# A change to a kernel

A Trainium2 kernel in raw Bass. Each change is traced through the code before it is run; then its result is given, and at the end why.

## The inputs

The reference program's inputs, by name, type and shape:

~~~text
L0_attn_x: float32 [2, 4096, 256]
L0_attn_weight_qkv: float32 [256, 768]
L0_attn_out_w: float32 [256, 256]
L0_attn_out_b: float32 [256]
L0_ffn_w1: float32 [1024, 256]
L0_ffn_b1: float32 [1024]
L0_ffn_w2: float32 [256, 1024]
L0_ffn_b2: float32 [256]
L1_attn_ln_gamma: float32 [256]
L1_attn_ln_beta: float32 [256]
L1_attn_W_up: float32 [256, 256]
L1_attn_b_up: float32 [256]
L1_attn_conv_w: float32 [128, 1, 3]
L1_attn_conv_b: float32 [128]
L1_attn_W_delta: float32 [128, 128]
L1_attn_b_delta: float32 [128]
L1_attn_W_B: float32 [128, 64]
L1_attn_W_C: float32 [128, 64]
L1_attn_A_log: float32 [128, 64]
L1_attn_D: float32 [128]
L1_attn_W_down: float32 [128, 256]
L1_attn_b_down: float32 [256]
L1_ffn_gate_w: float32 [16, 256]
L1_ffn_Wg: float32 [16, 512, 256]
L1_ffn_Wu: float32 [16, 512, 256]
L1_ffn_Wd: float32 [16, 256, 512]
L1_ffn_Ws_g: float32 [512, 256]
L1_ffn_Ws_u: float32 [512, 256]
L1_ffn_Ws_d: float32 [256, 512]
~~~

## The kernel

This version passes the check below. Parts that the changes do not touch are left out, as marked.

~~~python
from contextlib import ExitStack
import concourse.bass as bass
from concourse import mybir
F32 = mybir.dt.float32
F32R = mybir.dt.float32r
F16 = mybir.dt.float16
I32 = mybir.dt.int32
U32 = mybir.dt.uint32
ALU = mybir.AluOpType
ACT = mybir.ActivationFunctionType
AX_X = mybir.AxisListType.X
P = 128
BATCH = 2
SEQ = 4096
TOKENS = BATCH * SEQ
D = 256
DC = D // P
GROUP = 512
GT = GROUP // P
GROUPS = SEQ // GROUP
# ... lines 21 to 26 left out
    def wait_ge(self, sem, value):
        if value > self.passed.get(sem.name, 0):
            self.engine.wait_ge(sem, self.base.get(sem.name, 0) + value)
            self.passed[sem.name] = value
    def count_on(self, sem, base):
        self.base[sem.name], self.passed[sem.name] = base, 0
class Stage:
    def __init__(self, nc, ctx, sems, name):
        self.nc, self.ctx, self.sems, self.name = nc, ctx, sems, name
    def sb(self, name, shape, dtype=F32):
        return self.ctx.enter_context(self.nc.sbuf_tensor(f"{name}_sb", shape, dtype))
    def ring(self, name, n, shape, dtype=F32):
        return [self.sb(f"{name}{i}", shape, dtype) for i in range(n)]
    def ps(self, name, shape):
        return self.ctx.enter_context(self.nc.psum_tensor(name, shape, F32))
    def sem(self, name):
        return self.sems.enter_context(self.nc.semaphore(f"{self.name}_{name}"))
    def sem_ring(self, name, n):
        return [self.sem(f"{name}{i}") for i in range(n)]
# ... lines 46 to 53 left out
def merge(main, ahead):
    for _ in main:
        if ahead is not None and next(ahead, "end") == "end":
            ahead = None
    if ahead is not None:
# ... lines 59 to 68 left out
def along(main, side):
    for _ in main:
        if side is not None:
# ... lines 72 to 76 left out
class Constants(Stage):
    def __init__(self, nc, ctx, sems):
        super().__init__(nc, ctx, sems, "consts")
# ... lines 80 to 91 left out
class Fence:
    def __init__(self, nc, sems):
        self.sem = sems.enter_context(nc.semaphore("stage_end"))
# ... lines 95 to 102 left out
class LayerNorm(Stage):
    def __init__(self, nc, ctx, sems, name):
        super().__init__(nc, ctx, sems, name)
        self.stats = self.sb(f"{name}_stats", [P, GT, 6])
        self.moments = self.sb(f"{name}_moments", [P, GT, 2])
        self.rstd = self.sb(f"{name}_rstd", [P, 2, GT])
        self.s_stats = self.sem("stats")
        self.s_moments = self.sem("moments")
        self.s_eps = self.sem("eps")
        self.s_rstd = self.sem("rstd")
        self.s_normed = self.sem("normed")
def norm_statistics_vector(e, w, k, src, call):
    n = len(src)
    w.wait_ge(k.s_normed, call * n)
    for j in range(n):
        e.bn_stats(k.stats[:, j, :], src[j]).then_inc(k.s_stats, 1)
        w.wait_ge(k.s_stats, call * n + j + 1)
        e.bn_aggr(k.moments[:, j, :], k.stats[:, j, :]).then_inc(k.s_moments, 1)
def norm_rstd_gpsimd(e, w, k, consts, n, call):
    w.wait_ge(k.s_moments, (call + 1) * n)
    e.tensor_scalar(k.rstd[:, 0, 0:n], k.moments[:, 0:n, 1], LN_EPS, None, ALU.add).then_inc(k.s_eps, 1)
    w.wait_ge(k.s_eps, call + 1)
    w.wait_ge(consts.ready, CONSTS_READY)
    e.tensor_tensor(k.rstd[:, 1, 0:n], k.rstd[:, 0, 0:n], consts.minus_half[:, 0:n], ALU.pow).then_inc(k.s_rstd, 1)
def norm_shift_gpsimd(e, w, k, n, call):
    e.tensor_scalar(k.shift[:, 0, 0:n], k.moments[:, 0:n, 0], -1.0, None, ALU.mult).then_inc(k.s_shift, 1)
    w.wait_ge(k.s_shift, 2 * call + 1)
    w.wait_ge(k.s_rstd, call + 1)
    e.tensor_tensor(k.shift[:, 1, 0:n], k.shift[:, 0, 0:n], k.rstd[:, 1, 0:n], ALU.mult).then_inc(k.s_shift, 1)
def norm_apply_vector(e, w, k, src, dst, call):
    w.wait_ge(k.s_rstd, call + 1)
    for j in range(len(src)):
        e.tensor_scalar(dst[j], src[j], k.moments[:, j, 0:1], k.rstd[:, 1, j:j + 1],
                        ALU.subtract, ALU.mult).then_inc(k.s_normed, 1)
class KeysValues(Stage):
    def __init__(self, nc, ctx, sems):
        super().__init__(nc, ctx, sems, "kv")
        self.k16 = self.sb("k_low", [P, SEQ], F32R)
        self.k_hi = self.sb("k_hi", [P, SEQ], F32R)
        self.k_lo = self.sb("k_lo", [P, SEQ], F32R)
        self.v = self.sb("v_low_hi_lo", [P, SEQ // P, 3 * P], F32R)
HID_BANKS = 3
X_BUFFERS = 3
G_BUFFERS = 4
SLOTS = FFN_LAG + 1
ALL_HID = 8 * GROUPS
LN_STATS_AT = (8, 9)
LN_RSTD_AT = 10
# ... lines 151 to 158 left out
KEEPS = 5
class Layer0Weights(Stage):
    def __init__(self, nc, ctx, sems, a):
        super().__init__(nc, ctx, sems, "w0")
# ... lines 163 to 181 left out
        self.s_alpha = self.sem("alpha1_alpha2")
    def raw_room(self, room, ffn):
        self.raw_w1T = room.sb("w1T_raw", [P, DC, self.hidden])
        self.raw_w2T = room.sb("w2T_raw", [P, self.hb, D])
        self.raw_qkv = room.sb("qkv_raw", [P, 3 * DC, D])
# ... lines 187 to 192 stand in the diff
        self.wv_low = flat[:, 3 * D:4 * D].rearrange("p (c n) -> p c n", c=DC)
QKV_AT = -GROUP_LEAD
LATER_AT = QKV_AT + 9
LOW_AT = -13
M_AT = -12
# ... lines 198 to 210 left out
        for half in range(2):
# ... lines 212 to 221 left out
def weights0_vector(e, w, k, ffn, n):
    m_bank, other_bank = ffn.out_bank(1, 0), ffn.out_bank(1, 1)
# ... lines 224 to 233 left out
        for half in range(2):
# ... lines 235 to 238 left out
    if n == M_OUT_AT:
# ... lines 240 to 242 left out
        e.scalar_tensor_tensor(k.m_lo[:, :, :], both(m_bank), float(D) ** -0.5, f32(k.m_hi[:, :, :]), ALU.mult, ALU.subtract).then_inc(k.s_products, 1)
# ... lines 244 to 246 left out
    if n == VO_OUT_AT:
# ... lines 248 to 250 left out
        e.tensor_tensor(k.vo_lo[:, :, :], both(m_bank), f32(k.vo_hi[:, :, :]), ALU.subtract).then_inc(k.s_products, 1)
# ... lines 252 to 261 left out
def weights0_tensor(e, w, k, consts, ffn, n):
    m_bank, other_bank = ffn.out_bank(1, 0), ffn.out_bank(1, 1)
# ... lines 264 to 279 left out
        w.wait_ge(k.s_later, 48)
        w.wait_ge(k.s_products, 2)
        product(k.wv_low, 2 * DC, k.raw_wo)
class Ffn0(Stage):
    def __init__(self, nc, ctx, sems):
# ... lines 285 to 299 stand in the diff
        self.s_xt_16 = self.sem("xt_16")
        self.s_xt_hi = self.sem("xt_hi")
        self.s_xt_lo = self.sem("xt_lo")
        self.s_kv = self.sem("kv")
        self.s_hid = self.sem("hidden")
        self.s_gelu = self.sem("gelu")
        self.s_h_hi = self.sem("h_hi")
        self.s_h_lo = self.sem("h_lo")
        self.s_out = self.sem("out")
# ... lines 309 to 314 stand in the diff
    first = b * GROUPS
    for n in range(-GROUP_LEAD, ALL_HID + GATES_AT + 1):
        if 0 <= n < ALL_HID:
            hidden(8 * first + n)
        if 0 <= n - FFN_LAG < ALL_HID:
            out(8 * first + n - FFN_LAG)
        for g in range(GROUPS):
            if 0 <= n - 8 * g + GROUP_LEAD < GROUP_LEAD:
                load(first + g, n - 8 * g + GROUP_LEAD)
            if 0 < n - 8 * g - 7 <= GATES_AT:
# ... lines 325 to 337 stand in the diff
                    k.g_out[G % G_BUFFERS][:, :, :]).then_inc(k.s_g_saved[G % G_BUFFERS], 16)
    def after(G, s):
        if s == GATES_AT and G % 2:
            save(G - 1)
            save(G)
    ffn0_order(b, nothing, nothing, load, after, lambda n: weights0_sync(e, w, wt, a, n))
def ffn0_landings(k, b):
    n = (b + 1) * GROUPS
# ... lines 346 to 371 stand in the diff
            w.wait_ge(k.s_hid, 8 * (G - 1))
            e.tensor_tensor(k.xt_lo[G % 2][:, :], k.turn_bank[:, :], f32(k.xt_hi[G % 2][:, :]), ALU.subtract).then_inc(k.s_xt_lo, 1)
        if s == TURN1_AT + 2:
            cols = slice(G % GROUPS * GROUP, (G % GROUPS + 1) * GROUP)
            w.wait_ge(k.s_xt_hi, 2 * G + 2)
            e.tensor_tensor(kv.k_lo[:, cols], k.turn_bank[:, :], f32(kv.k_hi[:, cols]), ALU.subtract).then_inc(k.s_xt_lo, 1)
    def lower(H):
        w.wait_ge(k.s_h_hi, H + 1)
        w.wait_ge(k.s_out, H - SLOTS + 1)
        e.tensor_tensor(k.h_lo[H % SLOTS][:, :], k.hid_banks[H % HID_BANKS][:, :], f32(k.h_hi[H % SLOTS][:, :]),
                        ALU.subtract).then_inc(k.s_h_lo, 1)
# ... lines 383 to 387 left out
    def after(G, s):
        i = part(SCALE_AT, s)
        if i is not None:
# ... lines 391 to 393 left out
            w.wait_ge(k.s_g_saved[G % G_BUFFERS], 16 * (G // G_BUFFERS))
            e.tensor_tensor(k.g_out[G % G_BUFFERS][:, 2 * i:2 * i + 2, :], k.out_bank(G, i)[:, :].rearrange("p (t d) -> p t d", t=2),
                            wt.alpha2[:, :].unsqueeze(1).broadcast_to([P, 2, D]), ALU.mult).then_inc(k.s_alpha, 1)
    ffn0_order(b, hidden, nothing, load, after, lambda n: weights0_vector(e, w, wt, k, n))
def ffn0_gpsimd(e, w, k, wt, kv, consts, b):
    def keep(G):
        g = G % GROUPS
        x, blocks = k.x[G % X_BUFFERS], slice(g * GT, (g + 1) * GT)
        low, high = kv.v[:, blocks, 0:P], kv.v[:, blocks, P:2 * P]
        w.wait_ge(k.ln.s_normed, GT * (G + 1))
        w.wait_ge(k.s_kv, KEEPS * G)
        e.tensor_scalar(k.x_16[:, :, :], x[:, :, 0:P], 1.0, 0.0, ALU.mult, ALU.add).then_inc(k.s_kv, 1)
        e.tensor_scalar(high, x[:, :, P:D], 1.0, 0.0, ALU.mult, ALU.add).then_inc(k.s_kv, 1)
        w.wait_ge(k.s_kv, KEEPS * G + 1)
        e.tensor_scalar(low, k.x_16[:, :, :], 1.0, 0.0, ALU.mult, ALU.add).then_inc(k.s_kv, 1)
# ... lines 409 to 415 stand in the diff
        if s == TURN0_AT + 2:
            cols = slice(G % GROUPS * GROUP, (G % GROUPS + 1) * GROUP)
            w.wait_ge(k.s_xt_16, G + 1)
            e.tensor_scalar(kv.k16[:, cols], k.xt_16[G % 2][:, :], 1.0, 0.0, ALU.mult, ALU.add).then_inc(k.s_kv, 1)
    def after(G, s):
        if s == BIAS_AT:
            g_out = k.g_out[G % G_BUFFERS][:, :, :]
            w.wait_ge(k.s_alpha, 2 * (G + 1))
            w.wait_ge(wt.s_later, 48)
            e.tensor_tensor(g_out, g_out, wt.b2[:, :].unsqueeze(1).broadcast_to([P, GT, D]), ALU.add).then_inc(k.s_bias, 1)
    ffn0_order(b, nothing, nothing, load, after, nothing)
def ffn0_tensor(e, w, k, wt, kv, consts, b):
    def load(G, s):
        if s not in (TURN0_AT, TURN1_AT):
            return
        c, x = (TURN0_AT, TURN1_AT).index(s), k.x[G % X_BUFFERS]
        w.wait_ge(k.ln.s_normed, GT * (G + 1))
# ... lines 433 to 436 left out
        turned.then_inc(k.s_turned, 1)
    def hidden(H):
        G, f = divmod(H, 8)
        g = G % GROUPS
        cols = slice(g * GROUP, (g + 1) * GROUP)
# ... lines 442 to 450 left out
        G, block = divmod(H, 8)
# ... lines 452 to 467 left out
def ffn0_scalar(e, w, k, wt, kv, b):
    def load(G, s):
        if s == TURN0_AT + 1:
            w.wait_ge(k.s_turned, 2 * G + 1)
            w.wait_ge(k.s_kv, KEEPS * (G - 1))
# ... lines 473 to 475 left out
        if s == TURN1_AT + 1:
            g = G % GROUPS
            w.wait_ge(k.s_turned, 2 * G + 2)
            e.activation(kv.k_hi[:, g * GROUP:(g + 1) * GROUP], k.turn_bank[:, :], ACT.Copy).then_inc(k.s_xt_hi, 1)
# ... lines 480 to 493 left out
    def gate(G):
        g_out = k.g_out[G % G_BUFFERS][:, :, :]
        w.wait_ge(k.s_bias, G + 1)
        e.activation(g_out, g_out, ACT.Silu).then_inc(k.s_gate, 1)
# ... lines 498 to 503 left out
KEY_CHUNKS = SEQ // KEYS
KEY_BLOCKS = KEYS // P
TILES = SEQ // P
STEPS = TILES * KEY_CHUNKS
class Attention(Stage):
    def __init__(self, nc, ctx, sems):
        super().__init__(nc, ctx, sems, "attn")
# ... lines 511 to 514 left out
        self.q_hi = self.ring("q_hi_b", 2, [P, DC, GROUP], F32R)
        self.q_lo = self.ring("q_lo_b", 2, [P, DC, GROUP], F32R)
# ... lines 517 to 526 left out
        self.ln = LayerNorm(nc, ctx, sems, "ln1")
# ... lines 528 to 535 left out
        self.s_turned = self.sem("turned")
# ... lines 537 to 551 left out
        self.s_x = self.sem_ring("x_moved", 2)
# ... lines 553 to 558 left out
        self.s_split = self.sem("split")
        self.s_w_saved = self.sem_ring("split_saved", 2)
        self.outputs, self.q_asked = 0, 0
EXPERTS = 16
WEIGHTS = 3 * (EXPERTS + 1)
def raw_weight(a, r):
    expert, kind = divmod(r, 3)
    name = ("WgT", "WuT", "WdT")[kind]
    ap = a[name][expert] if expert < EXPERTS else a[("Ws_gT", "Ws_uT", "Ws_dT")[kind]]
    return ap.rearrange("(c p) n -> p c n", p=P)
def attention_order(b, scores, running_max, exponentials, turn, values, accumulate, queries, residual):
    first, last = b * STEPS, (b + 1) * STEPS - 1
    for band in range(DC):
        queries(b * GROUPS, band)
    scores(first, 0)
    scores(first, 1)
    running_max(first)
    exponentials(first)
    pending = None
    for i in range(first, last + 1):
        t, c = divmod(i, KEY_CHUNKS)
        if t % TILES + GT < TILES:
# ... lines 581 to 594 left out
        if pending is not None:
            next(pending, None)
        values(i, 1)
        accumulate(i)
        if c == KEY_CHUNKS - 1:
            if pending is not None:
                finish(pending)
            pending = residual(t)
# ... lines 603 to 609 stand in the diff
        view = raw_weight(a, r)
        e.dma_start(k.w_raw[r % 2][:, :].rearrange("p (c n) -> p c n", c=view.shape[1]), view).then_inc(k.s_w_raw[r % 2], 16)
    def split_save(r):
        w.wait_ge(k.s_split, 4 * (r + 1))
        e.dma_start(w_dram[0][r], f32(k.w_hi[r % 2][:, :])).then_inc(k.s_w_saved[r % 2], 16)
        e.dma_start(w_dram[1][r], f32(k.w_lo[r % 2][:, :])).then_inc(k.s_w_saved[r % 2], 16)
    def residual(t):
        if t % TILES and t <= WEIGHTS:
            split_save(t - 1)
        if t < WEIGHTS:
            split_load(t)
        rows = slice(t * P, (t + 1) * P)
        x, s_x, n = k.x[t % 2], k.s_x[t % 2], t // 2
        w.wait_ge(s_x, 32 * n)
        w.wait_ge(k.ln.s_normed, t - 1)
        e.dma_start(x[:, :], x_dram[rows, :]).then_inc(s_x, 16)
        w.wait_ge(k.s_gated, t - 1)
        e.dma_start(k.g[t % 2][:, :], g_dram[rows, :]).then_inc(k.s_g[t % 2], 16)
        yield
        yield
        w.wait_ge(k.s_x1, t + 1)
        e.dma_start(x1_dram[rows, :], x[:, :]).then_inc(s_x, 16)
# ... lines 632 to 637 stand in the diff
def attention_landings(k, b):
    n = (b + 1) * TILES
    saved = min(n, WEIGHTS)
# ... lines 641 to 647 stand in the diff
        e.tensor_tensor(k.q_lo[G % 2][:, band, :], k.misc[:, :], f32(k.q_hi[G % 2][:, band, :]), ALU.subtract).then_inc(k.s_q_lo, 1)
    def running_max(i):
        t, c = divmod(i, KEY_CHUNKS)
        v = k.cols[t % 2]
        w.wait_ge(k.s_scored, 2 * (i + 1))
# ... lines 653 to 661 left out
    def turn(i, half):
# ... lines 663 to 665 left out
        e.tensor_tensor(k.pt_lo[n % 2][:, :], k.pt[n % 2][:, :], f32(k.pt_hi[n % 2][:, :]), ALU.subtract).then_inc(k.s_pt_lo, 1)
# ... lines 667 to 685 left out
    def residual(t):
# ... lines 687 to 695 left out
        e.tensor_tensor(k.yt_lo[:, :, :], k.misc[:, 0:D].rearrange("p (c q) -> p c q", c=DC), f32(k.yt_hi[:, :, :]),
                        ALU.subtract).then_inc(k.s_yt_lo, 1)
        yield
        w.wait_ge(k.s_out, t + 1)
        e.tensor_tensor(acc[:, :], k.misc[:, D:2 * D], wt.out_b[:, :], ALU.add).then_inc(k.s_biased, 1)
        yield
        w.wait_ge(k.s_x1, t + 1)
# ... lines 703 to 710 stand in the diff
        w.wait_ge(k.s_w_saved[r % 2], 32 * (r // 2))
        e.tensor_scalar(hi, raw, 1.0, 0.0, ALU.mult, ALU.add).then_inc(k.s_split, 1)
        w.wait_ge(k.s_split, 4 * r + 2 * half + 1)
        e.tensor_tensor(lo, raw, f32(hi), ALU.subtract).then_inc(k.s_split, 1)
    def residual(t):
        acc, x, n = k.acc[t % 2], k.x[t % 2], t // 2
        yield
        for half in range(2 if t < WEIGHTS else 0):
            split(t, half)
        yield
        w.wait_ge(k.s_biased, t + 1)
        w.wait_ge(k.s_g[t % 2], 16 * (n + 1))
        e.tensor_tensor(acc[:, :], acc[:, :], k.g[t % 2][:, :], ALU.mult).then_inc(k.s_gated, 1)
        w.wait_ge(k.s_gated, t + 1)
        w.wait_ge(k.s_x[t % 2], 32 * n + 16)
# ... lines 726 to 731 stand in the diff
        t, c = divmod(i, KEY_CHUNKS)
        G = t // GT
        rows = slice((t % GT) * P, (t % GT + 1) * P)
        keys = slice(c * KEYS + half * BANK, c * KEYS + (half + 1) * BANK)
        out = k.scores[i % 2][:, half * BANK:(half + 1) * BANK]
# ... lines 737 to 744 left out
    def queries(G, band):
        tokens = slice((G % GROUPS) * GROUP, (G % GROUPS + 1) * GROUP)
# ... lines 747 to 756 left out
    def turn(i, half):
# ... lines 758 to 763 left out
        turned.then_inc(k.s_turned, 1)
# ... lines 765 to 797 left out
def attention_scalar(e, w, k, b):
    def exponentials(i):
# ... lines 800 to 802 left out
        w.wait_ge(k.s_turned, 2 * (i - 1))
# ... lines 804 to 807 left out
    def turn(i, half):
        n = 2 * i + half
        w.wait_ge(k.s_turned, n + 1)
# ... lines 811 to 824 left out
CHUNK = 512
CHUNKS = SEQ // CHUNK
# ... lines 827 to 831 left out
AHEAD = 2
# ... lines 833 to 835 left out
class ScanWeights(Stage):
    def __init__(self, nc, ctx, sems):
        super().__init__(nc, ctx, sems, "w1")
# ... lines 839 to 889 left out
    for half in range(2):
# ... lines 891 to 896 left out
    for half in range(2):
# ... lines 898 to 901 left out
def scan_weights_vector(e, w, k, bank, consts):
# ... lines 903 to 917 left out
    for n in range(4):
        e.tensor_copy(hi[n], raw[n]).then_inc(k.s_hi, 1)
        w.wait_ge(k.s_hi, n + 1)
        e.tensor_tensor(lo[n], raw[n], f32(hi[n]), ALU.subtract)
    w.wait_ge(k.s_select, 3)
    e.tensor_copy(k.select[:, :], k.raw_select[:, :]).then_inc(k.s_made, 1)
class Fills(Stage):
    def __init__(self, nc, ctx, sems, n):
        super().__init__(nc, ctx, sems, "fills")
# ... lines 927 to 975 left out
class Scan(Stage):
    def __init__(self, nc, ctx, sems, y_bank, decay_banks, c_bank):
        super().__init__(nc, ctx, sems, "scan")
# ... lines 979 to 1000 left out
        self.ln = LayerNorm(nc, ctx, sems, "ln_scan")
        self.ln.shift = self.sb("ln_scan_shift", [P, 2, GT])
        self.ln.s_shift = self.sem("ln_shift")
# ... lines 1004 to 1030 left out
class Helpers:
    def __init__(self):
        self.down, self.ahead = [], None
    def step(self):
# ... lines 1035 to 1037 left out
        elif self.ahead is not None and next(self.ahead, "end") == "end":
# ... lines 1039 to 1042 left out
    def end_ahead(self):
        if self.ahead is not None:
            finish(self.ahead)
            self.ahead = None
def scan_order(prepare, load_residual, load_b, broadcast_c, drive, recur, decay, read_out, add_up, keep, down):
    yield from prepare(0)
    helpers = Helpers()
    for i in range(-B_AHEAD, ITEMS + LAG + 1):
# ... lines 1051 to 1062 left out
        if 0 <= i + AHEAD < ITEMS:
            drive(i + AHEAD)
# ... lines 1065 to 1087 left out
def scan_sync(e, w, k, fills, wt, a, xn_dram, s_dram, b_dram):
    def prepare(c):
        for s in range(PREPARE_STEPS):
            if s == 0:
                if c > 0:
                    fills.wait_filled(w, "turned", c - 1, DC - 1)
                e.dma_start(k.xn[:, :, :], xn_dram[c * CHUNK:(c + 1) * CHUNK, :].rearrange("(j p) d -> p j d", p=P)).then_inc(k.s_xn, 16)
# ... lines 1095 to 1100 left out
    def rows(dram, c, pair):
        first = c * CHUNK + pair * 2 * P
        return dram[first:first + 2 * P, :].rearrange("(j p) d -> p j d", p=P)
    def load_residual(c):
        for pair in range(GT // 2):
            w.wait_ge(k.s_out[pair], 32 * c)
            e.dma_start(k.out[pair][:, :, :], rows(xn_dram, c, pair)).then_inc(k.s_out[pair], 16)
# ... lines 1108 to 1112 left out
    def down(c):
        for s in range(DOWN_STEPS):
            pair = part(PAIRS_AT, s - 2)
            if pair is not None:
# ... lines 1117 to 1123 left out
def scan_vector(e, w, k, fills, wt, consts):
    def statistics(c, half):
        w.wait_ge(k.s_xn, 16 * (c + 1))
        w.wait_ge(k.ln.s_normed, GT * c)
        for j in range(2 * half, 2 * half + 2):
            e.bn_stats(k.ln.stats[:, j, :], k.xn[:, j, :]).then_inc(k.ln.s_stats, 1)
            w.wait_ge(k.ln.s_stats, GT * c + j + 1)
            e.bn_aggr(k.ln.moments[:, j, :], k.ln.stats[:, j, :]).then_inc(k.ln.s_moments, 1)
    def turned_lower(c, ci):
# ... lines 1133 to 1135 left out
        e.tensor_tensor(k.yt_lo[:, ci, :], fills.bank("turned", c, ci), f32(k.yt_hi[:, ci, :]),
                        ALU.subtract).then_inc(fills.emptied("turned", c, ci), 1)
# ... lines 1138 to 1148 left out
    def c_lower(c):
        s = k.cc[c % 2]
        w.wait_ge(k.s_bc_hi, c + 1)
        e.tensor_tensor(s[STATES:P, :], fills.bank("bc", c, 1)[STATES:P, :], f32(s[STATES:P, :]),
                        ALU.subtract).then_inc(fills.emptied("bc", c, 1), 1)
    def prepare(c):
        for s in range(PREPARE_STEPS):
# ... lines 1156 to 1158 left out
            if half is not None:
                statistics(c, half)
            if ci is not None:
# ... lines 1162 to 1193 left out
    def down(c):
        for s in range(DOWN_STEPS):
# ... lines 1196 to 1198 left out
            if pair is not None:
# ... lines 1200 to 1202 left out
def scan_gpsimd(e, w, k, fills, wt, consts):
    A, B, C, X = (t[:, :] for t in k.temp)
    def u_lower(c):
        w.wait_ge(k.s_u_hi, c + 1)
        e.tensor_tensor(k.u_lo[:, :], k.u[c % 2][:, :], f32(k.u_hi[:, :]), ALU.subtract).then_inc(k.s_u_lo, 1)
# ... lines 1208 to 1210 left out
    def lost(c):
# ... lines 1212 to 1215 left out
        e.tensor_tensor(A, A, B, ALU.subtract).then_inc(k.s_soft, 1)
# ... lines 1217 to 1227 left out
    def prepare(c):
        for s in range(PREPARE_STEPS):
            if c == 0 and s == 0:
                scan_weights_gpsimd(e, w, wt)
            if s == STATISTICS_AT[1] + 1:
                norm_rstd_gpsimd(e, w, k.ln, consts, GT, c)
                norm_shift_gpsimd(e, w, k.ln, GT, c)
# ... lines 1235 to 1256 left out
    def gated_lower(c):
        w.wait_ge(k.s_g_hi, c + 1)
        e.tensor_tensor(k.u_lo[:, :], X, f32(k.u_hi[:, :]), ALU.subtract).then_inc(k.s_g_lo, 1)
# ... lines 1260 to 1267 left out
def scan_tensor(e, w, k, fills, wt, consts):
    def turned(c, ci):
        w.wait_ge(k.ln.s_normed, GT * (c + 1))
# ... lines 1271 to 1299 left out
    def prepare(c):
        for s in range(PREPARE_STEPS):
# ... lines 1302 to 1304 left out
            if ci is not None:
# ... lines 1306 to 1357 left out
    def down(c):
        for s in range(DOWN_STEPS):
# ... lines 1360 to 1362 left out
            if pair is not None:
# ... lines 1364 to 1366 left out
def scan_scalar(e, w, k, fills, wt):
    A, B, C, X = (t[:, :] for t in k.temp)
    def apply(c, half):
        w.wait_ge(k.ln.s_shift, 2 * c + 2)
        w.wait_ge(k.s_xn, 16 * (c + 1))
        for j in range(2 * half, 2 * half + 2):
            e.activation(k.xn[:, j, :], k.xn[:, j, :], ACT.Identity, bias=k.ln.shift[:, 1, j:j + 1],
                         scale=k.ln.rstd[:, 1, j:j + 1]).then_inc(k.ln.s_normed, 1)
# ... lines 1375 to 1435 left out
    def prepare(c):
        for s in range(PREPARE_STEPS):
# ... lines 1438 to 1440 left out
            if half is not None:
                apply(c, half)
            if ci is not None:
# ... lines 1444 to 1535 left out
class Experts(Stage):
    def __init__(self, nc, ctx, sems):
        super().__init__(nc, ctx, sems, "moe")
# ... lines 1539 to 1543 left out
        with ExitStack() as blocks:
            room = Stage(nc, blocks, sems, "blocks")
# ... lines 1546 to 1549 left out
            with ExitStack() as tmp:
                room = Stage(nc, tmp, sems, "chosen")
                self.scores = room.sb("moe_scores", [P, LISTS, SEQ // P])
                with ExitStack() as inner:
                    self.shared_room(Stage(nc, inner, sems, "shared"))
                with ExitStack() as inner:
                    self.choose_room(Stage(nc, inner, sems, "choose"))
            with ExitStack() as tmp:
                room = Stage(nc, tmp, sems, "experts")
                self.w_hi = room.ring("expert_hi", 4, [P, 1024], F32R)
                self.w_lo = room.ring("expert_lo", 4, [P, 1024], F32R)
        self.s_x = self.sem_ring("x_landed", 2)
        self.s_gather = self.sem_ring("gathered", 2)
        self.s_saved = self.sem_ring("saved", 2)
# ... lines 1564 to 1581 left out
    def shared_room(self, room):
        self.gate_raw = room.sb("gate_raw", [P, DC, EXPERTS])
        self.gate_hi = room.sb("gate_hi", [P, DC, EXPERTS], F32R)
        self.gate_lo = room.sb("gate_lo", [P, DC, EXPERTS], F32R)
        self.logits = room.ring("logits", 2, [P, GT, EXPERTS])
        self.small = room.ring("softmax_small", 2, [P, 2, GT])
        self.ws_hi = room.ring("shared_hi", 3, [P, 1024], F32R)
        self.ws_lo = room.ring("shared_lo", 3, [P, 1024], F32R)
    def choose_room(self, room):
        full = [P, LISTS, TILES]
        self.group, self.below = room.sb("group", [P, P]), room.sb("below", [P, P])
        self.lists = room.sb("lists", full)
        self.bits, self.trial, self.step = (room.sb(name, [P, 1], I32) for name in ("bits", "trial", "step"))
        self.count, self.need, self.tie, self.value = (room.sb(name, [P, 1]) for name in ("count", "need", "tie", "value"))
        self.room, self.offset = room.sb("room", [P, 1]), room.sb("offset", [P, 1])
        self.above, self.equal, self.rank, self.tmp = (room.sb(name, full) for name in ("above", "equal", "rank", "tmp"))
        self.row_i, self.iota_i = room.sb("row_i", [P, BATCH * TILES], I32), room.sb("iota_i", [P, COLS32], I32)
        self.row_f, self.iota_f = room.sb("row_f", [P, BATCH * TILES]), room.sb("iota_f", [P, COLS32])
        self.left = room.ring("onehot_left", 2, [P, TILES, 2 * ROWS16])
# ... lines 1601 to 1624 left out
def moe_sync(e, w, k, fills, a, pace, xn_dram, acc_dram, list_dram, w_dram, last):
    def load(q):
        if q >= 2:
            fills.wait_filled(w, "moe_turned", q - 2, DC - 1)
        e.dma_start(k.x[q % 2][:, :, :], xn_dram[q * GROUP:(q + 1) * GROUP, :].rearrange("(j p) d -> p j d", p=P)).then_inc(k.s_x[q % 2], 16)
    def prepare():
        e.dma_start(k.gate_raw[:, :, :], a["gateT"].rearrange("(c p) n -> p c n", p=P)).then_inc(k.s_gate_raw, 16)
        load(0)
        for kind in range(3):
            for half, slot in enumerate((k.ws_hi[kind], k.ws_lo[kind])):
                e.dma_start(f32(slot[:, :]), w_dram[half][3 * EXPERTS + kind]).then_inc(k.s_ws[kind], 16)
            yield
    def keep(q, pair):
        fills.wait_emptied(w, "moe_down", q, 2 * pair)
        fills.wait_emptied(w, "moe_down", q, 2 * pair + 1)
        rows = acc_dram[q * GROUP + pair * 2 * P:q * GROUP + (pair + 1) * 2 * P, :]
        e.dma_start(rows.rearrange("(j p) d -> p j d", p=P), k.out[pair][:, :, :]).then_inc(k.s_saved[pair], 16)
    def shared(q, s):
# ... lines 1643 to 1645 left out
        if pair is not None:
# ... lines 1647 to 1659 left out
    def fetch(r):
# ... lines 1661 to 1665 left out
        for half, slot in enumerate((k.w_hi[r % 4], k.w_lo[r % 4])):
            e.dma_start(f32(slot[:, :]), w_dram[half][r]).then_inc(k.s_w[r % 4], 16)
    def routed(q, s):
        expert, b = divmod(q - ALL_GROUPS, BATCH)
        kind = part(FETCH_AT, s)
        if b == 0 and kind is not None:
            fetch(3 * expert + kind)
    yield from moe_order(pace, prepare(), shared, choose(), routed, last)
def moe_landings(k):
    each = 16 * ALL_GROUPS
    return [(k.s_x[0], each // 2), (k.s_x[1], each // 2), (k.s_saved[0], each), (k.s_saved[1], each),
# ... lines 1677 to 1701 left out
def moe_scalar(e, w, k, fills, pace, last):
# ... lines 1703 to 1716 left out
    def scores(q):
        lg, sm = k.logits[q % 2], k.small[q % 2]
        b, tile = divmod(q * GT, TILES)
# ... lines 1720 to 1744 left out
    def choose():
        yield
        for half in range(2):
            fills.wait_filled(w, "by_list", half)
            e.activation(flat(k.equal)[:, half * BANK:(half + 1) * BANK], fills.bank("by_list", half), ACT.Copy).then_inc(fills.emptied("by_list", half), 1)
        for half in range(2):
# ... lines 1751 to 1759 left out
        for half in range(2):
            back(half, "row", k.above)
        yield
        for half in range(2):
# ... lines 1764 to 1781 left out
    def block(q, s):
        c, f, h = part(TURN_AT, s - 1), part(GATE_AT, s - 1), part(UP_AT, s - 2)
        if c is not None:
            turn(q, c)
        if f is not None:
# ... lines 1787 to 1789 left out
        if h is not None:
            upper(q, h)
    def shared(q, s):
# ... lines 1793 to 1798 left out
        if j is not None:
            keep(q, j)
    def routed(q, s):
        block(q, s)
        j = part(DOWN_AT, s - 1)
        if j is not None:
            weigh(q, j)
    yield from moe_order(pace, prepare_steps(), shared, choose(), routed, last)
def moe_gpsimd(e, w, k, fills, consts, pace, xn_dram, acc_dram, last):
    def gate_weights():
# ... lines 1809 to 1811 left out
        e.tensor_tensor(k.gate_lo[:, :, :], k.gate_raw[:, :, :], f32(k.gate_hi[:, :, :]), ALU.subtract).then_inc(k.s_gate_w, 1)
    def lower(q, f):
# ... lines 1814 to 1816 left out
        e.tensor_tensor(k.h_lo[:, f, :], k.g[f][:, :], f32(k.h_hi[:, f, :]), ALU.subtract).then_inc(k.s_h_lo, 1)
    def choose():
# ... lines 1819 to 1829 left out
        e.iota(k.row_i[:, :], [[P, BATCH * TILES]], base=0, channel_multiplier=1).then_inc(k.s_made, 1)
        e.iota(k.iota_i[:, :], [[1, COLS32]], base=0, channel_multiplier=0).then_inc(k.s_made, 1)
        yield from no_steps(CHOOSE_STEPS - 3 - 2 * LISTS)
        over_tiles = lambda ap: ap.unsqueeze(2).broadcast_to([P, TILES, ROWS16])
        for l in range(LISTS):
# ... lines 1835 to 1839 left out
            e.tensor_tensor(A[:, :, 0:ROWS16], hot, over_tiles(k.row_f[:, b * TILES:(b + 1) * TILES]), ALU.mult).then_inc(k.s_hot, 1)
# ... lines 1841 to 1848 left out
    def gather(x, j):
# ... lines 1850 to 1855 left out
        e.indirect_dma_start(k.x[x % 2][:, j, :], None, xn_dram,
# ... lines 1857 to 1866 left out
    def shared(q, s):
# ... lines 1868 to 1870 left out
        if h is not None:
            lower(q, h)
    def routed(q, s):
# ... lines 1874 to 1876 left out
        if h is not None:
            lower(q, h)
        if j is not None:
            scatter(q, j)
    yield from moe_order(pace, prepare_steps(), shared, choose(), routed, last)
def moe_vector(e, w, k, fills, consts, pace, last):
    def turn(q, c):
# ... lines 1884 to 1886 left out
        e.tensor_tensor(k.xt_lo[q % 2][:, c, :], fills.bank("moe_turned", q, c), f32(k.xt_hi[q % 2][:, c, :]),
                        ALU.subtract).then_inc(fills.emptied("moe_turned", q, c), 1)
# ... lines 1889 to 1900 left out
    def choose():
        A, E, T, R = (flat(t) for t in (k.above, k.equal, k.tmp, k.rank))
# ... lines 1903 to 1941 left out
        fills.wait_filled(w, "before", "equal")
        fills.wait_emptied(w, "need")
        e.scalar_tensor_tensor(k.room[:, :], fills.bank("before", "equal")[:, 0:1], -1.0, k.need[:, :],
                               ALU.mult, ALU.add).then_inc(fills.emptied("before", "equal"), 1)
        fills.wait_emptied(w, "before", "equal")
        w.wait_ge(k.s_pick, PICK_RANKS + 4)
        e.scalar_tensor_tensor(T, R, k.room[:, :], E, ALU.is_le, ALU.mult).then_inc(k.s_pick, 1)
# ... lines 1949 to 1952 left out
        e.tensor_scalar(T, A, -2.0 * SEQ, 2.0 * SEQ - 1.0, ALU.mult, ALU.add).then_inc(k.s_pick, 1)
        yield
        fills.wait_filled(w, "before", "above")
        e.tensor_copy(k.offset[:, :], fills.bank("before", "above")[:, 0:1]).then_inc(fills.emptied("before", "above"), 1)
        fills.wait_emptied(w, "before", "above")
        w.wait_ge(k.s_pick, PICK_RANKS + 8)
        e.scalar_tensor_tensor(T, R, k.offset[:, :], T, ALU.add, ALU.add).then_inc(k.s_pick, 1)
        at, slot, half = PICK_SLOTS, A.bitcast(I32), R.bitcast(I32)
# ... lines 1961 to 1972 left out
        for half in range(2):
            fills.wait_emptied(w, "row", half)
            fills.wait_emptied(w, "col", half)
        over_tiles = lambda ap, n: ap.unsqueeze(2).broadcast_to([P, TILES, n])
        over_cols = lambda ap, n: ap.unsqueeze(1).broadcast_to([P, TILES, n])
        for l in range(LISTS):
# ... lines 1979 to 1982 left out
            e.tensor_tensor(hot, over_tiles(k.above[:, l, :], ROWS16), over_cols(k.iota_f[:, 0:ROWS16], ROWS16), ALU.is_equal).then_inc(k.s_pick, 1)
# ... lines 1984 to 1990 left out
    def block(q, s):
        c, f = part(TURN_AT, s - 2), part(UP_AT, s - 1)
        if c is not None:
            turn(q, c)
        if f is not None:
# ... lines 1996 to 2003 left out
def moe_tensor(e, w, k, fills, consts, pace):
    def turn(q, c):
        x = q - ALL_GROUPS
        if x < 0:
            w.wait_ge(k.s_x[q % 2], 16 * (q // 2 + 1))
# ... lines 2009 to 2059 left out
    def block(q, s):
        c, g, f, j = part(TURN_AT, s), part(GATE_AT, s), part(UP_AT, s), part(DOWN_AT, s)
        if c is not None:
            turn(q, c)
        if g is not None:
            up(q, 0, "moe_gate", g)
        if f is not None:
            up(q, 1, "moe_up", f)
        if j is not None:
# ... lines 2069 to 2077 left out
        for half in range(2):
# ... lines 2079 to 2083 left out
    def choose():
        w.wait_ge(k.s_scores, ALL_GROUPS)
        for half in range(2):
# ... lines 2087 to 2106 left out
        from_counts(k.below, ends, "before", "equal")
        yield
        w.wait_ge(k.s_pick, PICK_RANKS + 7)
        from_counts(k.below, ends, "before", "above")
# ... lines 2111 to 2117 left out
        for l in range(LISTS):
# ... lines 2119 to 2123 left out
            for t in range(TILES):
                last = e.matmul(bank[0:2 * ROWS16, 0:COLS32], k.left[l % 2][:, t, :], k.right(l)[:, t, :],
                                start=(t == 0), stop=(t == TILES - 1))
# ... lines 2127 to 2135 left out
class Combine(Stage):
    def __init__(self, nc, ctx, sems, attn):
        super().__init__(nc, ctx, sems, "combine")
# ... lines 2139 to 2141 left out
        used = [(attn.s_recip, BATCH * TILES), (attn.s_xn, 16 * BATCH * TILES), (attn.s_x[0], 16 * BATCH * TILES),
                (attn.s_x[1], 16 * BATCH * TILES), (attn.s_g[0], 8 * BATCH * TILES), (attn.s_g[1], 8 * BATCH * TILES)]
        steps = BATCH * STEPS
        used += [(attn.s_chunk_max, steps), (attn.s_max, steps), (attn.s_exp, steps), (attn.s_scaled, steps), (attn.s_acc, steps),
                 (attn.s_sum, steps), (attn.s_scored, 2 * steps), (attn.s_turned, 2 * steps)]
        self.bases = used
        sems = [sem for sem, _ in used]
        self.s_landed, self.s_saved = sems[0:5], sems[5:10]
        self.s_silu, self.s_pool, self.s_vector = sems[10:13]
# ... lines 2151 to 2153 left out
def final_rows(dram, g):
    rows = dram[g * GROUP:(g + 1) * GROUP, :]
# ... lines 2156 to 2169 left out
def last_order(begin, first, second, end):
    begin()
    for g in range(ALL_GROUPS):
        if g == LAST:
            yield from no_steps(DOWN_STEPS)
        first(g)
# ... lines 2176 to 2179 left out
def combine_sync(e, w, k, scan, moe, x1_dram, s_dram, moe_dram, out_dram):
    def load(g):
# ... lines 2182 to 2185 left out
        e.dma_start(k.x[n][:, :, :], final_rows(x1_dram, g)).then_inc(k.s_landed[n], 16)
# ... lines 2187 to 2199 left out
    def first(g):
# ... lines 2201 to 2210 left out
    yield from last_order(begin, first, second, end)
def combine_scalar(e, w, k):
    def first(g):
# ... lines 2214 to 2216 left out
    yield from last_order(lambda: combine_bases(w, k), first, nothing, nothing)
def product(e, w, k, g, s_done, before):
# ... lines 2219 to 2222 left out
def add_residual(e, w, k, g, s_done, before):
    x, m = k.x[g % FINAL_SLOTS][:, :, :], k.m[g % FINAL_SLOTS][:, :, :]
    w.wait_ge(s_done, 2 * before + 1)
    e.tensor_tensor(x, x, m, ALU.add).then_inc(s_done, 1)
def combine_gpsimd(e, w, k):
    def first(g):
# ... lines 2229 to 2234 left out
    yield from last_order(lambda: combine_bases(w, k), first, second, nothing)
def combine_vector(e, w, k, fills, scan):
# ... lines 2237 to 2244 left out
    def first(g):
# ... lines 2246 to 2252 left out
    yield from last_order(lambda: combine_bases(w, k), first, second, nothing)
# ... lines 2254 to 2264 left out
def two_layers(nc, a, out_dram):
    scratch = lambda name, shape: nc.dram_tensor(name, shape, F32, kind="Internal").ap()
    g_dram = scratch("g_scratch", [TOKENS, D])
    x1_dram = scratch("x1_scratch", [TOKENS, D])
    xn_dram = scratch("xn1_scratch", [TOKENS, D])
# ... lines 2270 to 2273 left out
    w_dram = [scratch(f"w_{half}_scratch", [WEIGHTS, P, 1024]) for half in ("hi", "lo")]
    with ExitStack() as ctx:
        consts = Constants(nc, ctx, ctx)
        fence = Fence(nc, ctx)
        with ExitStack() as stage:
            kv = KeysValues(nc, stage, ctx)
            w0 = Layer0Weights(nc, stage, ctx, a)
# ... lines 2281 to 2286 stand in the diff
            w1 = ScanWeights(nc, stage, ctx)
            room = Stage(nc, stage, ctx, "layer1")
            y_bank = room.ps("y_bank", [P, BANK])
            decay_banks = [room.ps(f"decay_bank{i}", [P, CHUNK]) for i in range(DECAY_BANKS)]
            c_bank = room.ps("c_pair", [P, PAIR, CHUNK])
# ... lines 2292 to 2294 left out
            combine = Combine(nc, stage, ctx, attn)
        def tensor(e):
            w, pace = Waits(e), Pace()
            for b in range(BATCH):
                ffn0_tensor(e, w, ffn, w0, kv, consts, b)
                fence.compute(e, w, 1 + 2 * b)
                attention_tensor(e, w, attn, w0, kv, consts, b)
                fence.compute(e, w, 2 + 2 * b)
            layer1_steps(scan_tensor(e, w, scan, fills, w1, consts), moe_tensor(e, w, moe, fills, consts, pace), pace)
        def scalar(e):
            w, pace = Waits(e), Pace()
            for b in range(BATCH):
                ffn0_scalar(e, w, ffn, w0, kv, b)
                fence.compute(e, w, 1 + 2 * b)
                attention_scalar(e, w, attn, b)
                fence.compute(e, w, 2 + 2 * b)
            layer1_steps(scan_scalar(e, w, scan, fills, w1), moe_scalar(e, w, moe, fills, pace, combine_scalar(e, w, combine)), pace)
        def vector(e):
            w, pace = Waits(e), Pace()
# ... lines 2314 to 2320 stand in the diff
            w, pace = Waits(e), Pace()
            constants_gpsimd(e, w, consts)
# ... lines 2323 to 2329 stand in the diff
        def sync(e):
            w, pace = Waits(e), Pace()
# ... lines 2332 to 2338 stand in the diff
            layer1_steps(scan_sync(e, w, scan, fills, w1, a, xn_dram, s_dram, b_dram), experts, pace)
            for sem, value in scan_weights_landings(w1) + scan_landings(scan) + moe_landings(moe):
                w.wait_ge(sem, value)
            e.drain()
        block = ctx.enter_context(nc.Block())
# ... lines 2344 to 2348 left out
def kernel(**inputs):
# ... lines 2350 to 2398 left out
    return out.reshape(BATCH, SEQ, D)
~~~

## The check

Each version is built for the chip and then run in the instruction-level simulator with its race detector on. The run must end, and the outputs must be finite and agree with the reference within bounds. A version can fail by a data race, a semaphore race, a deadlock, NaN or inf, wrong values, a read of memory that it has not written, or a refusal by the build. The simulator fills memory that was never written with NaN and refuses most reads of bytes that still belong to an earlier tile.

## Change 1, to the kernel above

~~~diff
--- before.py
+++ after.py
@@ -187,6 +187,7 @@
         self.raw_wo = room.sb("wo_raw", [P, DC, D])
         self.low = room.sb("low_band", [P, 3 * DC, P], F16)
         self.raw_w1 = ffn.g_out[0:2]
+    def late_raw(self, ffn):
         flat = ffn.g_out[2][:, :, :].rearrange("p a b -> p (a b)")
         self.wk = flat[:, 0:DC * D].rearrange("p (c n) -> p c n", c=DC)
         self.wq_low = flat[:, 2 * D:3 * D].rearrange("p (c n) -> p c n", c=DC)
@@ -285,15 +286,13 @@
         super().__init__(nc, ctx, sems, "ffn")
         self.banks = [self.ps(f"ffn_bank{i}", [P, BANK]) for i in range(8)]
         self.turn_bank, self.hid_banks, self.out_banks = self.banks[0], self.banks[1:4], self.banks[4:8]
-        self.x = self.ring("x_b", X_BUFFERS, [P, GT, D])
         self.xt_hi = self.ring("xt_hi_b", 2, [P, GROUP], F32R)
         self.xt_lo = self.ring("xt_lo_b", 2, [P, GROUP], F32R)
         self.xt_16 = self.ring("xt_16_b", 2, [P, GROUP], F16)
         self.x_16 = self.sb("x_16_b", [P, GT, P], F16)
-        self.g_out = self.ring("g_out_b", G_BUFFERS, [P, GT, D])
+        self.g_out = self.ring("g_out_b", 2, [P, GT, D])
         self.h_hi = self.ring("h_hi_b", SLOTS, [P, GROUP], F32R)
         self.h_lo = self.ring("h_lo_b", SLOTS, [P, GROUP], F32R)
-        self.ln = LayerNorm(nc, ctx, sems, "ln0")
         self.s_x = self.sem_ring("x_landed", X_BUFFERS)
         self.s_g_saved = self.sem_ring("g_saved", G_BUFFERS)
         self.s_turned = self.sem("turned")
@@ -309,6 +308,12 @@
         self.s_alpha = self.sem("alpha")
         self.s_bias = self.sem("bias")
         self.s_gate = self.sem("gate")
+    def late_room(self, nc, ctx, sems):
+        room = Stage(nc, ctx, sems, "ffn_late")
+        self.above = room.sb("below_x_b", [P, 192])
+        self.x = room.ring("x_b", X_BUFFERS, [P, GT, D])
+        self.g_out += room.ring("g_late_b", G_BUFFERS - 2, [P, GT, D])
+        self.ln = LayerNorm(nc, ctx, sems, "ln0")
     def out_bank(self, G, i):
         return self.out_banks[2 * (G % 2) + i]
 def ffn0_order(b, hidden, out, load, after, begin):
@@ -325,13 +330,31 @@
                 after(first + g, n - 8 * g - 7)
         if b == 0:
             begin(n)
+AHEAD = GROUPS
+AHEAD_LOAD, AHEAD_STATS, AHEAD_APPLY = SEQ // P - 4, SEQ // P - 3, SEQ // P - 2
+def ffn0_load(e, w, k, x_dram, G):
+    w.wait_ge(k.s_turned, 2 * (G - X_BUFFERS + 1))
+    w.wait_ge(k.s_kv, KEEPS * (G - X_BUFFERS + 1))
+    e.dma_start(k.x[G % X_BUFFERS][:, :, :], x_dram[G * GROUP:(G + 1) * GROUP, :].rearrange("(j p) d -> p j d", p=P)).then_inc(k.s_x[G % X_BUFFERS], 16)
+def ffn0_statistics(e, w, k, G, half):
+    x = k.x[G % X_BUFFERS]
+    w.wait_ge(k.s_x[G % X_BUFFERS], 16 * (G // X_BUFFERS + 1))
+    w.wait_ge(k.ln.s_normed, GT * G)
+    for j in (2 * half, 2 * half + 1):
+        e.bn_stats(k.ln.stats[:, j, :], x[:, j, :]).then_inc(k.ln.s_stats, 1)
+        w.wait_ge(k.ln.s_stats, GT * G + j + 1)
+        e.bn_aggr(k.ln.moments[:, j, :], k.ln.stats[:, j, :]).then_inc(k.ln.s_moments, 1)
+def ffn0_apply(e, w, k, G, half):
+    x = k.x[G % X_BUFFERS]
+    w.wait_ge(k.ln.s_rstd, G + 1)
+    for j in (2 * half, 2 * half + 1):
+        e.tensor_scalar(x[:, j, :], x[:, j, :], k.ln.moments[:, j, 0:1], k.ln.rstd[:, 1, j:j + 1],
+                        ALU.subtract, ALU.mult).then_inc(k.ln.s_normed, 1)
 def ffn0_sync(e, w, k, wt, a, b, g_dram):
     x_dram = a["x"]
     def load(G, s):
-        if s == 0:
-            w.wait_ge(k.s_turned, 2 * (G - X_BUFFERS + 1))
-            w.wait_ge(k.s_kv, KEEPS * (G - X_BUFFERS + 1))
-            e.dma_start(k.x[G % X_BUFFERS][:, :, :], x_dram[G * GROUP:(G + 1) * GROUP, :].rearrange("(j p) d -> p j d", p=P)).then_inc(k.s_x[G % X_BUFFERS], 16)
+        if s == 0 and G != AHEAD:
+            ffn0_load(e, w, k, x_dram, G)
     def save(G):
         w.wait_ge(k.s_gate, G + 1)
         e.dma_start(g_dram[G * GROUP:(G + 1) * GROUP, :].rearrange("(j p) d -> p j d", p=P),
@@ -346,26 +369,12 @@
     return [(sem, 16 * len(range(i, n, X_BUFFERS))) for i, sem in enumerate(k.s_x)] + [
         (sem, 16 * n // G_BUFFERS) for sem in k.s_g_saved]
 def ffn0_vector(e, w, k, wt, kv, b):
-    def statistics(G, half):
-        x = k.x[G % X_BUFFERS]
-        w.wait_ge(k.s_x[G % X_BUFFERS], 16 * (G // X_BUFFERS + 1))
-        w.wait_ge(k.ln.s_normed, GT * G)
-        for j in (2 * half, 2 * half + 1):
-            e.bn_stats(k.ln.stats[:, j, :], x[:, j, :]).then_inc(k.ln.s_stats, 1)
-            w.wait_ge(k.ln.s_stats, GT * G + j + 1)
-            e.bn_aggr(k.ln.moments[:, j, :], k.ln.stats[:, j, :]).then_inc(k.ln.s_moments, 1)
-    def apply(G, half):
-        x = k.x[G % X_BUFFERS]
-        w.wait_ge(k.ln.s_rstd, G + 1)
-        for j in (2 * half, 2 * half + 1):
-            e.tensor_scalar(x[:, j, :], x[:, j, :], k.ln.moments[:, j, 0:1], k.ln.rstd[:, 1, j:j + 1],
-                            ALU.subtract, ALU.mult).then_inc(k.ln.s_normed, 1)
     def load(G, s):
         first, half = part(LN_STATS_AT, s), part(LN_APPLY_AT, s)
-        if first is not None:
-            statistics(G, first)
-        if half is not None:
-            apply(G, half)
+        if first is not None and G != AHEAD:
+            ffn0_statistics(e, w, k, G, first)
+        if half is not None and G != AHEAD:
+            ffn0_apply(e, w, k, G, half)
         if s == TURN0_AT + 2:
             w.wait_ge(k.s_xt_16, G + 1)
             w.wait_ge(k.s_xt_hi, 2 * G + 1)
@@ -409,7 +418,7 @@
         w.wait_ge(k.s_kv, KEEPS * G + 2)
         e.tensor_tensor(kv.v[:, blocks, 2 * P:3 * P], x[:, :, P:D], f32(high), ALU.subtract).then_inc(k.s_kv, 1)
     def load(G, s):
-        if s == LN_RSTD_AT:
+        if s == LN_RSTD_AT and G != AHEAD:
             norm_rstd_gpsimd(e, w, k.ln, consts, GT, G)
         if s == KEEP_AT:
             keep(G)
@@ -603,7 +612,7 @@
     finish(pending)
 def nothing(*_):
     return None
-def attention_sync(e, w, k, b, a, g_dram, x1_dram, xn_dram, w_dram):
+def attention_sync(e, w, k, ffn, b, a, g_dram, x1_dram, xn_dram, w_dram):
     x_dram = a["x"]
     def split_load(r):
         w.wait_ge(k.s_split, 4 * (r - 1))
@@ -632,6 +641,8 @@
         yield
         w.wait_ge(k.ln.s_normed, t + 1)
         e.dma_start(xn_dram[rows, :], k.xn[:, :]).then_inc(k.s_xn, 16)
+        if t == AHEAD_LOAD:
+            ffn0_load(e, w, ffn, a["x"], AHEAD)
     attention_order(b, nothing, nothing, nothing, nothing, nothing, nothing, nothing, residual)
     if (b + 1) * TILES <= WEIGHTS:
         split_save((b + 1) * TILES - 1)
@@ -641,7 +652,7 @@
     return [(k.s_x[0], 16 * n), (k.s_x[1], 16 * n), (k.s_g[0], 16 * n // 2),
             (k.s_g[1], 16 * n // 2), (k.s_xn, 16 * n)] + [
         (sem, 32 * len(range(i, saved, 2))) for i, sem in enumerate(k.s_w_saved)]
-def attention_vector(e, w, k, wt, b):
+def attention_vector(e, w, k, ffn, wt, b):
     def queries(G, band):
         w.wait_ge(k.s_q_hi, DC * G + band + 1)
         w.wait_ge(k.s_scored, 8 * GT * (G - 1))
@@ -703,8 +714,13 @@
         norm_statistics_vector(e, w, k.ln, [x[:, :]], t)
         w.wait_ge(k.s_xn, 16 * t)
         norm_apply_vector(e, w, k.ln, [x[:, :]], [k.xn[:, :]], t)
+        for half in range(2):
+            if t == AHEAD_STATS:
+                ffn0_statistics(e, w, ffn, AHEAD, half)
+            if t == AHEAD_APPLY:
+                ffn0_apply(e, w, ffn, AHEAD, half)
     attention_order(b, nothing, running_max, nothing, turn, nothing, accumulate, queries, residual)
-def attention_gpsimd(e, w, k, consts, b):
+def attention_gpsimd(e, w, k, ffn, consts, b):
     def split(r, half):
         raw, hi, lo = (t[r % 2][:, half * BANK:(half + 1) * BANK] for t in (k.w_raw, k.w_hi, k.w_lo))
         w.wait_ge(k.s_w_raw[r % 2], 16 * (r // 2 + 1))
@@ -726,6 +742,8 @@
         e.tensor_tensor(x[:, :], x[:, :], acc[:, :], ALU.add).then_inc(k.s_x1, 1)
         yield
         norm_rstd_gpsimd(e, w, k.ln, consts, 1, t)
+        if t == AHEAD_STATS:
+            norm_rstd_gpsimd(e, w, ffn.ln, consts, GT, AHEAD)
     attention_order(b, nothing, nothing, nothing, nothing, nothing, nothing, nothing, residual)
 def attention_tensor(e, w, k, wt, kv, consts, b):
     def scores(i, half):
@@ -2281,6 +2299,8 @@
             with ExitStack() as half:
                 ffn = Ffn0(nc, half, ctx)
                 w0.raw_room(Stage(nc, half, ctx, "w0_raw"), ffn)
+                ffn.late_room(nc, half, ctx)
+                w0.late_raw(ffn)
             with ExitStack() as half:
                 attn = Attention(nc, half, ctx)
         with ExitStack() as stage:
@@ -2314,7 +2334,7 @@
             for b in range(BATCH):
                 ffn0_vector(e, w, ffn, w0, kv, b)
                 fence.compute(e, w, 1 + 2 * b)
-                attention_vector(e, w, attn, w0, b)
+                attention_vector(e, w, attn, ffn, w0, b)
                 fence.compute(e, w, 2 + 2 * b)
             layer1_steps(scan_vector(e, w, scan, fills, w1, consts), moe_vector(e, w, moe, fills, consts, pace, combine_vector(e, w, combine, fills, scan)), pace)
         def gpsimd(e):
@@ -2323,7 +2343,7 @@
             for b in range(BATCH):
                 ffn0_gpsimd(e, w, ffn, w0, kv, consts, b)
                 fence.compute(e, w, 1 + 2 * b)
-                attention_gpsimd(e, w, attn, consts, b)
+                attention_gpsimd(e, w, attn, ffn, consts, b)
                 fence.compute(e, w, 2 + 2 * b)
             experts = moe_gpsimd(e, w, moe, fills, consts, pace, xn_dram, acc_dram, combine_gpsimd(e, w, combine))
             layer1_steps(scan_gpsimd(e, w, scan, fills, w1, consts), experts, pace)
@@ -2332,7 +2352,7 @@
             for b in range(BATCH):
                 ffn0_sync(e, w, ffn, w0, a, b, g_dram)
                 fence.queue(e, w, 1 + 2 * b, ffn0_landings(ffn, b) + weights0_landings(w0))
-                attention_sync(e, w, attn, b, a, g_dram, x1_dram, xn_dram, w_dram)
+                attention_sync(e, w, attn, ffn, b, a, g_dram, x1_dram, xn_dram, w_dram)
                 fence.queue(e, w, 2 + 2 * b, attention_landings(attn, b))
             last = combine_sync(e, w, combine, scan, moe, x1_dram, s_dram, acc_dram, out_dram)
             experts = moe_sync(e, w, moe, fills, a, pace, xn_dram, acc_dram, list_dram, w_dram, last)
~~~

### Trace

1. Hunks in diff order.
- `raw_room`/`late_raw`: the views `wk`, `wq_low`, `wv_low` over `g_out[2]` are made in a later call.
- `Ffn0.__init__`: `x` and `ln` removed; `g_out` becomes two buffers.
- `late_room`: a pad `[P, 192]`, three `x`, two more `g_out`, then LayerNorm `ln0`.
- New globals `AHEAD = GROUPS`, `AHEAD_LOAD`, `AHEAD_STATS`, `AHEAD_APPLY`; helpers `ffn0_load`, `ffn0_statistics`, `ffn0_apply`.
- `ffn0_sync`, `ffn0_vector`, `ffn0_gpsimd`: load, statistics, apply and rstd gain the guard `G != AHEAD`.
- `attention_sync`, `attention_vector`, `attention_gpsimd`: take `ffn` and run those four pieces with `AHEAD` at fixed `t`.
- `two_layers`: calls `late_room` and `late_raw`; call arguments updated.

2. Construction order. `raw_room` takes `ffn.g_out[0:2]`, which exists. `late_room` extends `g_out` to four, then `late_raw` reads `g_out[2]`. The `wv_low` line follows inside `late_raw`, where `flat` is defined. `LayerNorm(nc, ctx, sems, "ln0")` keeps its semaphore names, and the room adds none. All names exist before the engine functions run.

3. Intended values, with `AHEAD` = 8. SEQ // P = 32, so the times are t = 28, 29, 30, all in batch 0. `ffn0_load` uses slot 8 % 3 = 2 and waits `s_turned` 12 and `s_kv` 30, both met since batch 0 ends at 16 and 40. `s_x[2]` has landings for G = 2, 5, 8, so it reaches 48, and the statistics wait 16 * (8 // 3 + 1) = 48. `s_normed` 32 is met by eight groups. The intended counts agree.

4. Cross-engine order of the intended plan. At t = 29 vector finishes its own apply, then issues the group's statistics; gpsimd has already issued the rstd for t = 29 and then waits `s_moments` 36. At t = 30 vector waits `s_rstd` 9, produced at t = 29. No cycle. `ffn0_landings` in batch 1 waits 16 * 5 = 80 on `s_x[2]` for G = 2, 5, 8, 11, 14, which still matches.

5. Placement. x[2] and `ln0` must lie above everything in `Attention`. The pad adds 192 * 4 = 768 bytes per partition. `Attention`'s buffers and FFN_LAG are in omitted lines, so neither the overlap nor the total can be formed. That question stays open.

6. Which value does `AHEAD` have when the functions run? The diff assigns `AHEAD = GROUPS` at module level, after `ffn0_order`. Further down the same file, unindented between `CHUNKS = SEQ // CHUNK` and `class ScanWeights(Stage):`, stands `AHEAD = 2`. `scan_order` uses it: `if 0 <= i + AHEAD < ITEMS: drive(i + AHEAD)`. The diff does not rename or remove it.

7. Python looks up a global in a function body at the call. `two_layers` is called after the whole module has executed, so every body sees the last assignment, 2. `AHEAD` is not a default argument or a closure constant in the new helpers: `if s == 0 and G != AHEAD:` and `ffn0_load(e, w, ffn, a["x"], AHEAD)` read the global directly. `AHEAD_LOAD`, `AHEAD_STATS` and `AHEAD_APPLY` have no printed second definition and stay 28, 29, 30. Step 3 is thus corrected: its value 8 never takes effect.

8. Run batch 0 with 2.
- Sync: G = 0 and G = 1 load into x[0] and x[1]. For G = 2 the guard is false, and no DMA is issued.
- Vector: statistics and apply run for G = 0 and 1. `s_moments` and `s_normed` reach 8 each. G = 2 has neither.
- Gpsimd: rstd for G = 0 and 1, so `s_rstd` is 2; none for G = 2.

9. Next accesses. Vector's `ffn0_statistics` for G = 3, half 0, has `w.wait_ge(k.ln.s_normed, GT * G)` = 12. The value is 8. The only printed increments of this semaphore are in `ffn0_apply`, four per group. On vector, apply(3) stands behind statistics(3) in program order, and apply(2) exists only in `attention_vector` at t = 30, later on the same queue. Vector cannot pass.

10. Could another engine supply those four? Tensor's `load(2, TURN0_AT)` waits `k.ln.s_normed` >= GT * 3 = 12 and stops. Gpsimd's `keep(2)` waits the same 12, and its rstd for G = 3 would wait `s_moments` 16; either way it stops. Sync's load of G = 4 needs `s_turned` 4, which the two earlier groups give, but its load of G = 5 needs `s_turned` 6 and stops too. `Waits.wait_ge` adds only a base, and no printed line gives `ln0` semaphores one. Nothing frees 12.

11. Could a race or a bad read come earlier? Loading G = 3 writes x[0] after `s_turned` 2 and `s_kv` 5, the unchanged waits. Group 2 reads of x[2] are all behind 12 on `s_normed`, so the unwritten buffer is not read by turn or keep. Loads for groups 0 and 1 keep their orders. The weight preparation uses `g_out[2]` through the same views as before, and the names of its waits are not changed.

12. Could the build fail before the hang through space? The growth is 768 bytes, the total cannot be formed, and the same late buffers were already in the half before; this remains a smaller risk. An overlap with `Attention` would only matter after fence 1, which is never reached.

13. Ranking. The rebinding of `AHEAD` to 2 holds on every schedule and stops batch 0 at its third group: vector, tensor and gpsimd all need `s_normed` 12 while it stays at 8, and the increments sit behind vector's own wait. The forecast is a deadlock, with a space refusal the only plausible earlier event.

Verdict before the run: it deadlocks (chance of passing: 3 in 100).

### Result

The version deadlocked.

~~~text
DeadlockException: Deadlock detected!
simulate(): machine quiescent with 41 timeline(s) still parked — deadlock:
  core 0 I-188: parked on SemWait { wait: SyncWait { sync_type: semaphore, id: 136, ant_name: Some("ln0_normed"), wait_mode: sem_ge_imm, wait_value: Some(12), wait_reg: None }, receive_overhead_ns: 29 }
~~~

## Trying a fix

Steps 6 to 10 found it: the message's `ln0_normed` is `k.ln.s_normed`, and its 12 is GT * 3, against 8 from groups 0 and 1. The new constant needs its own name; renaming the scan's `AHEAD = 2` could miss uses in left-out lines.

~~~diff
--- before.py
+++ after.py
@@ -331,5 +331,5 @@
         if b == 0:
             begin(n)
-AHEAD = GROUPS
+AHEAD_GROUP = GROUPS
 AHEAD_LOAD, AHEAD_STATS, AHEAD_APPLY = SEQ // P - 4, SEQ // P - 3, SEQ // P - 2
 def ffn0_load(e, w, k, x_dram, G):
@@ -354,5 +354,5 @@
     x_dram = a["x"]
     def load(G, s):
-        if s == 0 and G != AHEAD:
+        if s == 0 and G != AHEAD_GROUP:
             ffn0_load(e, w, k, x_dram, G)
     def save(G):
@@ -372,7 +372,7 @@
     def load(G, s):
         first, half = part(LN_STATS_AT, s), part(LN_APPLY_AT, s)
-        if first is not None and G != AHEAD:
+        if first is not None and G != AHEAD_GROUP:
             ffn0_statistics(e, w, k, G, first)
-        if half is not None and G != AHEAD:
+        if half is not None and G != AHEAD_GROUP:
             ffn0_apply(e, w, k, G, half)
         if s == TURN0_AT + 2:
@@ -419,5 +419,5 @@
         e.tensor_tensor(kv.v[:, blocks, 2 * P:3 * P], x[:, :, P:D], f32(high), ALU.subtract).then_inc(k.s_kv, 1)
     def load(G, s):
-        if s == LN_RSTD_AT and G != AHEAD:
+        if s == LN_RSTD_AT and G != AHEAD_GROUP:
             norm_rstd_gpsimd(e, w, k.ln, consts, GT, G)
         if s == KEEP_AT:
@@ -643,5 +643,5 @@
         e.dma_start(xn_dram[rows, :], k.xn[:, :]).then_inc(k.s_xn, 16)
         if t == AHEAD_LOAD:
-            ffn0_load(e, w, ffn, a["x"], AHEAD)
+            ffn0_load(e, w, ffn, a["x"], AHEAD_GROUP)
     attention_order(b, nothing, nothing, nothing, nothing, nothing, nothing, nothing, residual)
     if (b + 1) * TILES <= WEIGHTS:
@@ -717,7 +717,7 @@
         for half in range(2):
             if t == AHEAD_STATS:
-                ffn0_statistics(e, w, ffn, AHEAD, half)
+                ffn0_statistics(e, w, ffn, AHEAD_GROUP, half)
             if t == AHEAD_APPLY:
-                ffn0_apply(e, w, ffn, AHEAD, half)
+                ffn0_apply(e, w, ffn, AHEAD_GROUP, half)
     attention_order(b, nothing, running_max, nothing, turn, nothing, accumulate, queries, residual)
 def attention_gpsimd(e, w, k, ffn, consts, b):
@@ -744,5 +744,5 @@
         norm_rstd_gpsimd(e, w, k.ln, consts, 1, t)
         if t == AHEAD_STATS:
-            norm_rstd_gpsimd(e, w, ffn.ln, consts, GT, AHEAD)
+            norm_rstd_gpsimd(e, w, ffn.ln, consts, GT, AHEAD_GROUP)
     attention_order(b, nothing, nothing, nothing, nothing, nothing, nothing, nothing, residual)
 def attention_tensor(e, w, k, wt, kv, consts, b):
~~~

All eight uses then read 8, so batch 0 handles groups 0 to 7 as before and group 8 runs once, at t = 28, 29 and 30. Its counts agree: `s_x[2]` 48, `s_moments` 36, `s_rstd` 9, `s_normed` 36. The remaining risk is placement: the 192-column pad must lift `x[2]` and `ln0` above all of `Attention`, whose sizes are left out. An overlap would now show as a race or a refused read, which the deadlock hid. Chance of passing: 82 in 100.

The patched version passed the check.

The pass confirms that the separate name ends the deadlock, and that the forecast's placement risk does not show in the simulator; it was not run on a chip. The patch cures the fault: it adds no wait and gives up no part of the change, so group 8 is still the one moved. It leaves the scan's `AHEAD = 2` untouched.

## Why change 1 failed

A function body looks a module-level name up when its line runs, so in bodies that run after the whole module has executed the last binding in the file holds; that is Python's rule. The hang follows from the code: an unmet wait whose increments lie behind it in one instruction stream. Before the change, load, statistics, rstd and apply had no guard on the group, and none of them read `AHEAD`. A chip would hang too, because each engine follows its own stream and no other printed line raises the count. Chip behaviour: not run.

The trace in hindsight. Steps 6 and 7 decided it, with the counts in 8 to 10. The message names no engine: by steps 9 and 10, vector, tensor and gpsimd each have a wait for 12, and vector may first stop at an earlier wait. The missing four increments stay behind vector either way.

Steps 5 and 12 left the room above `Attention` and the space total open, since those lines are left out. The failing version reached `simulate()`, so its build had space. The patched version leaves the 768-byte pad and the late buffers as the change placed them, and it passes, so the check finds no harmful overlap there; for the chip this settles nothing. The plan of steps 3 and 4, with group 8 loaded at t = 28, is likewise borne out by that pass in the simulator.

To carry over. When a change adds a module-level name that function bodies read, search the whole file for another assignment of it, and trace the loops with the value bound last.
